# A change to a kernel

A Trainium2 kernel in raw Bass. Each change is traced through the code before it is run; then its result is given, and at the end why.

## The inputs

From the reference program:

~~~python
kernel_name = 'mk_decoder_postln_d2_seqx_r8_d99d10'
~~~

The reference program's inputs, by name, type and shape:

~~~text
x: float32 [64, 128, 128]
ctx_1024: float32 [64, 77, 128]
fside_BxSxS2_0: float32 [64, 128, 77]
mask_BxSxS2_ik1: int32 [64, 128, 77]
L0_attn_fw_Win: float32 [128, 512]
L0_attn_fw_convw: float32 [256, 4]
L0_attn_fw_convb: float32 [256]
L0_attn_fw_Wx: float32 [256, 40]
L0_attn_fw_Wdt: float32 [8, 256]
L0_attn_fw_bdt: float32 [256]
L0_attn_fw_Alog: float32 [256, 16]
L0_attn_fw_D: float32 [256]
L0_attn_fw_Wout: float32 [256, 128]
L0_attn_bw_Win: float32 [128, 512]
L0_attn_bw_convw: float32 [256, 4]
L0_attn_bw_convb: float32 [256]
L0_attn_bw_Wx: float32 [256, 40]
L0_attn_bw_Wdt: float32 [8, 256]
L0_attn_bw_bdt: float32 [256]
L0_attn_bw_Alog: float32 [256, 16]
L0_attn_bw_D: float32 [256]
L0_attn_bw_Wout: float32 [256, 128]
L0_attn_fwn_w: float32 [128]
L0_attn_fwn_b: float32 [128]
L0_attn_fin_w: float32 [128]
L0_attn_fin_b: float32 [128]
L0_attn_ff_W1: float32 [128, 256]
L0_attn_ff_b1: float32 [256]
L0_attn_ff_W2: float32 [256, 128]
L0_attn_ff_b2: float32 [128]
L0_xattn_wq_k: float32 [128, 128]
L0_xattn_wq_b: float32 [128]
L0_xattn_wk_k: float32 [128, 128]
L0_xattn_wk_b: float32 [128]
L0_xattn_wv_k: float32 [128, 128]
L0_xattn_wv_b: float32 [128]
L0_xattn_wo_k: float32 [128, 128]
L0_xattn_wo_b: float32 [128]
L0_ffn_ln1_g: float32 [128]
L0_ffn_ln1_b: float32 [128]
L0_ffn_ln2_g: float32 [128]
L0_ffn_ln2_b: float32 [128]
L0_ffn_wq: float32 [128, 128]
L0_ffn_bq: float32 [128]
L0_ffn_wk: float32 [128, 128]
L0_ffn_bk: float32 [128]
L0_ffn_wv: float32 [128, 128]
L0_ffn_bv: float32 [128]
L0_ffn_wo: float32 [128, 128]
L0_ffn_bo: float32 [128]
L0_ffn_gate_w: float32 [128, 8]
L0_ffn_gate_b: float32 [8]
L0_ffn_w1: float32 [8, 128, 512]
L0_ffn_b1: float32 [8, 512]
L0_ffn_w2: float32 [8, 512, 128]
L0_ffn_b2: float32 [8, 128]
L1_attn_Wq: float32 [128, 128]
L1_attn_Wk: float32 [128, 128]
L1_attn_Wv: float32 [128, 128]
L1_attn_Wo: float32 [128, 128]
L1_attn_qn_w: float32 [8]
L1_attn_kn_w: float32 [8]
L1_xattn_wq_w: float32 [128, 128]
L1_xattn_wq_b: float32 [128]
L1_xattn_wk_w: float32 [128, 128]
L1_xattn_wk_b: float32 [128]
L1_xattn_wv_w: float32 [128, 128]
L1_xattn_wv_b: float32 [128]
L1_xattn_wo_w: float32 [128, 128]
L1_xattn_wo_b: float32 [128]
L1_ffn_clip_x: float32 [1]
L1_ffn_clip_down: float32 [1]
L1_ffn_w_gate: float32 [352, 128]
L1_ffn_w_up: float32 [352, 128]
L1_ffn_w_down: float32 [128, 352]
~~~

## The kernel

This version passes the check below. Parts that the changes do not touch are left out, as marked.

~~~python
from contextlib import ExitStack
import numpy as np
import concourse.bass as bass
from concourse import mybir
F32 = mybir.dt.float32
BF16 = mybir.dt.bfloat16
I32 = mybir.dt.int32
ALU = mybir.AluOpType
ACT = mybir.ActivationFunctionType
AX = mybir.AxisListType
P = 128
B, S, D = 64, 128, 128
# ... lines 13 to 16 left out
GT = GB * S
# ... lines 18 to 49 left out
def attention(nc, const, banks, tag, x_in, x_out, wq, wk, wv, wo, scale, bq=None, bk=None, bv=None, bo=None,
# ... lines 51 to 83 left out
    with ExitStack() as st:
        def sb(name, shape, dt=F32):
            return st.enter_context(nc.sbuf_tensor(f"{tag}_{name}", shape, dt))
# ... lines 87 to 103 left out
        xT = sb("xT", [P, GT])
        cT = sb("cT", [P, kt]) if ctx is not None else xT
# ... lines 106 to 139 left out
        s_nmT = sem("max_rows"); s_st = sem("shifted", 4); s_e = sem("exp", 4)
# ... lines 141 to 256 left out
        def _(pe):
# ... lines 258 to 261 left out
            def prep(u, g, par):
# ... lines 263 to 274 left out
                if u == "q":
                    ins = pe.matmul(bankP[:], w[:, 0, :], xT[:], start=True, stop=True)
                if u == "k":
                    ins = pe.matmul(bankP[:, 0:kt], w[:, 1, :], cT[:], start=True, stop=True)
                if u in ("qt", "kt"):
                    for b in range(GB):
                        ins = pe.matmul(bankP[:, b * S:(b + 1) * S], xT[:, b * S:(b + 1) * S], w[:, 0 if u == "qt" else 1, :],
# ... lines 282 to 409 left out
        def _(act):
# ... lines 411 to 420 left out
            def prep(u, g, par):
                if u == "x":
                    evac(g, "x", xT[:], bankP[:])
# ... lines 424 to 446 left out
            def exp(b, lm, c):
# ... lines 448 to 462 left out
            def step(i, lb, c, live):
# ... lines 464 to 473 left out
                else:
                    k, chunk = turned_chunk(c)
                    if live(k):
                        exp(b - k, (lb - k) % 8, chunk)
# ... lines 478 to 823 left out
        def sb(name, shape, dt=F32):
            return st.enter_context(nc.sbuf_tensor(f"moe_{name}", shape, dt))
# ... lines 826 to 1238 left out
            run(0)
            with dve.Fori(1, QTURNS - 1) as i:
                run(i)
            run(QTURNS - 1, last=True)
            for k in range(LOADS):
                finish(0, k)
            with dve.Fori(1, NG // LOADS) as i:
                for k in range(LOADS):
                    finish(i, k)
        @block.gpsimd
        def _(pool):
            n = 0
            def then(ins):
                nonlocal n
                n += 1
                ins.then_inc(s_pool.sem, 1)
                pool.wait_ge(s_pool.sem, n)
            for e in range(E):
                then(pool.memset(rank[:, e:e + 1], float(E - e)))
            then(pool.memset(ones[:], 1.0))
            then(pool.memset(below[:], 1.0))
            then(pool.affine_select(out=below[:], in_=below[:], compare_op=ALU.is_gt, fill=0.0, base=0,
                                    pattern=[[1, P]], channel_multiplier=-1))
            then(pool.iota(full[:], [[P, TILES]], base=0, channel_multiplier=0, allow_small_or_imprecise_dtypes=True))
            then(pool.iota(number[:], [[1, SORTED]], base=0, channel_multiplier=0, allow_small_or_imprecise_dtypes=True))
            then(pool.iota(token[:].rearrange("p g b -> p (g b)"), [[P, TILES]], base=1, channel_multiplier=1, allow_small_or_imprecise_dtypes=True))
            then(pool.iota(spare[:].rearrange("p q b -> p (q b)"), [[P, SORTED]], base=B * S + 1, channel_multiplier=1, allow_small_or_imprecise_dtypes=True))
            then(pool.memset(go_on[:], 1.0))
            then(pool.memset(go_on[:, :, 0:1], 0.0))
            then(pool.memset(zero[:], 0.0))
            pool.sem_inc(s_set.sem, 1)
            def powers(s_in, s_mid_, s_out, g, l):
                pool.wait_ge(s_in.sem, s_in.at(g + 1))
                pool.sem_inc(s_step, 1)
                pool.tensor_tensor(scl[:, g, 0, :], nv[:, l, 0, :], half_pow[:, 0:GB], ALU.pow).then_inc(s_mid_.sem, 1)
                pool.wait_ge(s_mid_.sem, s_mid_.at(g + 1))
                pool.sem_inc(s_step, 1)
                pool.tensor_tensor(scl[:, g, 1, :], scl[:, g, 0, :], nv[:, l, 1, :], ALU.mult).then_inc(s_out.sem, 1)
            with pool.Fori(0, TURNS) as i:
                for l in range(2):
                    g = 2 * i + l
                    powers(s_var, s_pw, s_pow, g, l)
                    pool.wait_ge(s_x[l].sem, s_x[l].at(i + 1))
                    pool.sem_inc(s_step, 1)
                    pool.tensor_tensor(flat(xs[:, g]), flat(xs[:, g]), flat(x1s[:, g]), ALU.add).then_inc(s_add.sem, 1)
            pool.wait_ge(s_zero.sem, 16 * GB)
            with pool.Fori(0, TURNS) as i:
                for l in range(2):
                    pool.wait_ge(s_ix.sem, s_ix.at(2 * i + l + 1))
                    pool.sem_inc(s_step, 1)
                    pool.wait_ge(s_hs.sem, s_hs.at(2 * i + l + 1))
                    pool.sem_inc(s_step, 1)
                    for b in range(GB):
                        pool.indirect_dma_start(rows_in, bass.IndirectOffsetOnAxis(ix[:, l, b:b + 1], 0), hs[:, l, b, :], None).then_inc(s_sc[l].sem, 16)
            with pool.Fori(0, QTURNS) as i:
                for l in range(2):
                    pool.wait_ge(s_to.sem, s_to.at(2 * i + l + 1))
                    pool.sem_inc(s_step, 1)
                    for b in range(GB):
                        pool.wait_ge(s_ye.sem, s_ye.at(GB * (2 * i + l) + b + 1))
                        pool.sem_inc(s_step, 1)
                        pool.indirect_dma_start(results, bass.IndirectOffsetOnAxis(ixo[:, l, b:b + 1], 0), ye[:, l, b, :], None).then_inc(s_sy[l].sem, 16)
            def add(i, k):
                g = LOADS * i + k
                pool.wait_ge(s_co[k].sem, s_co[k].at(i + 1))
                pool.sem_inc(s_step, 1)
                pool.tensor_tensor(flat(xs[:, g]), flat(xs[:, g]), flat(x1s[:, g]), ALU.add).then_inc(s_fin[0].sem, 1)
            def close(i, first=False):
                for k in range(0, LOADS, 2):
                    add(i, k)
                    for l in range(2):
                        if not first or k:
                            powers(s_fvar, s_fpw, s_fpow, LOADS * i + k - 2 + l, l)
            close(0, first=True)
            with pool.Fori(1, NG // LOADS) as i:
                close(i)
            for l in range(2):
                powers(s_fvar, s_fpw, s_fpow, NG - 2 + l, l)
def mamba(nc, const, banks, x, y, a):
    DI, NS, RANK, CK, NC = 256, 16, 8, 4, 2
# ... lines 1319 to 1325 stand in the diff
    FAR = 1e28
    A_MIN = 1e-25
    ident, half_pow = const["ident"], const["half_pow"]
    pre = ("fw_", "bw_")
    def par_(name):
        return a["L0_attn_" + name]
    ORDER = {6: (["xT", "o", "c1", "z1", "dt0", "m0"], ["xT", "c1", "z1", "dt0", "o"]),
             7: (["c0", "z0", "xd", "dt1", "yT", "m1"], ["f", "c0", "z0", "xd", "dt1"])}
    PREP, FF = ("xT", "c0", "c1", "z0", "z1", "xd", "dt0", "dt1"), ("yT", "m0", "m1", "f")
    def happens(g, d, name):
        if name in PREP:
            return 2 * g + d < 2 * NG - 1
        return g >= 1 or (name == "o" and d == 1)
    place = {}
    for k in (6, 7):
        n = 0
        for name in ORDER[k][1]:
            if name in PREP:
                place[-1, 1, name] = (k, n)
                n += 1
        for g in range(NG + 1):
            for d in range(2):
                for name in ORDER[k][d]:
                    if happens(g, d, name) and not (g == NG and d == 1 and name == "o"):
                        place[g, d, name] = (k, n)
                        n += 1
    def use(g, d, name):
        if isinstance(g, int):
            return place[g, d, name]
        k, n = place[1, d, name]
        return k, n + (g - 1) * (len(ORDER[k][0]) + len(ORDER[k][1]))
    def use_first(name):
        return place[-1, 1, name]
    PE_AT = ({0: ["xT"], 1: ["c0:0"], 2: ["c0:1", "o:0", "c0:2"], 7: ["o:1", "c0:3"], 8: ["o:2"], 10: ["z0"], 11:
              ["c1:0", "c1:1", "c1:2", "c1:3"], 14: ["z1", "xd:0", "xd:1"], 17: ["dt0"], 18: ["dt1"], 21: ["yT:0"],
              22: ["yT:1"], 24: ["m0"], 27: ["m1"]},
             {0: ["f:0", "xT"], 1: ["f:1", "c1:0"], 2: ["c0:0"], 3: ["c1:1", "c1:2"], 6: ["c0:1"], 7: ["c1:3"], 8:
              ["c0:2"], 9: ["c0:3"], 12: ["z0"], 14: ["z1", "xd:0", "xd:1"], 16: ["dt0"], 17: ["dt1"], 21: ["o:0"],
              23: ["o:1", "o:2"]})
    ACT_AT = ({1: ["xT"], 12: ["c0"], 13: ["o"], 14: ["z0"], 16: ["o_norm", "c1"], 18: ["z1"], 19: ["xd"], 21: ["dt0"], 25:
               ["dt1", "exp", "yT"], 27: ["log"], 28: ["move"], 29: ["m1"], 31: ["m0"]},
              {2: ["xT"], 3: ["f"], 8: ["f_norm"], 12: ["c1"], 14: ["c0"], 15: ["f_out"], 16: ["z0"], 18: ["z1",
               "xd"], 22: ["dt0"], 23: ["dt1"], 24: ["exp"], 26: ["log", "o"], 28: ["move"], 31: ["o_norm"]})
    DVE_AT = ({0: ["y"], 11: ["o_stats"], 14: ["z0", "u"], 15: ["z0_read"], 17: ["z1"], 18: ["z1_read"], 22: ["rest"], 23:
               ["e"], 29: ["lo"], 30: ["dtu"]},
              {2: ["y", "f_stats"], 8: ["f_affine"], 13: ["u", "z0"], 14: ["z0_read"], 15: ["z1"], 16: ["z1_read"], 21: ["rest"],
               22: ["e"], 25: ["o_stats"], 28: ["dtu"], 29: ["lo"]})
    POOL_AT = ({4: ["gated"], 15: ["o_pow"], 31: ["dt", "far"]},
               {8: ["f_pow"], 13: ["out_pow"], 14: ["gated"], 26: ["dt"], 30: ["o_pow"], 31: ["far"]})
    LAST = ("y", "gated", "o", "o_stats", "o_pow", "o_norm")
    def side(at, g, d, k):
        for what in at[d].get(k, []):
            name = what.split(":")[0]
            kind = name if name in PREP else ("o" if name in LAST else ("f" if name[0] == "f" and name != "far" else name))
            if kind in ("u", "z0_read", "z1_read", "move", "exp", "log", "rest", "lo", "e", "dtu", "dt", "far"):
                kind = "xT"
            if kind == "out_pow":
                kind = "f"
            if not isinstance(g, int) or happens(g, d, kind):
                yield what
    with ExitStack() as st:
        def sb(name, shape, dt=F32):
            return st.enter_context(nc.sbuf_tensor(f"m_{name}", shape, dt))
        def sem(name, per=1):
            return Count(nc.alloc_semaphore(f"m_{name}"), per)
        Bd = nc.dram_tensor("m_B", (2, NS, GT), F32, kind="Internal").ap()
        flip = sb("flip", [P, P])
        selC = sb("selC", [CROW + NS, NS, P], BF16)
        win = sb("win", [P, 2, 2 * DI])
        wck = sb("wck", [P, 2, CK, DI])
        cb = sb("cb", [P, 2, NC])
        wx = sb("wx", [P, 2, NC, XM])
        wdt = sb("wdt", [RANK, 2, DI])
        bdt = sb("bdt", [P, 2, NC])
        A = sb("A", [P, 2, NC, NS])
        Dp = sb("Dp", [P, 2, NC])
        wo = sb("wo", [P, 2, NC, D])
        nw = sb("nw", [P, 3])
        fin = sb("fin", [P, 2, D])
        w1 = sb("w1", [P, DI])
        b1 = sb("b1", [P, NC])
        w2 = sb("w2", [P, NC, D])
        yTb = sb("yTb", [P, GT])
        xg = sb("xg", [P, 2, GB, D])
        xTp = sb("xTp", [P, GB, PADS + S])
        cc = sb("cc", [P, NC, GT])
        tu = sb("tu", [P, NC, GT])
        tz = sb("tz", [P, NC, GT])
        one = sb("one", [P, 1])
        u = sb("u", [P, 2, NC, GT])
        sz = sb("sz", [P, 2, NC, GT])
        xd = sb("xd", [XM, GT])
        ch_hi = sb("C_hi", [CROW + NS, GT], BF16)
        ch_r = sb("C_rest", [CROW + NS, GT])
        ch_mid = sb("C_mid", [CROW + NS, GT], BF16)
        Cs = sb("Cs", [CROW + NS, 2, GT], BF16)
        Bb = sb("Bb", [P, 2, NS, GT])
# ... lines 1423 to 1429 stand in the diff
        md = sb("md", [P, NC, GT])
        ff = sb("ff", [P, GB, D])
        xo = sb("xo", [P, 2, GB, D])
        ost = sb("ost", [P, 3, GB, 8])
        ovar = sb("ovar", [P, 3, 4, GB])
        s_w = sem("weights"); s_set = sem("setup"); s_A = sem("rates"); s_x = sem("x_loaded", 16)
        s_store = [sem(f"stored{l}", 16) for l in range(2)]
        s_pb = {k: sem(f"side{k}_written") for k in (6, 7)}
        s_pf = {k: sem(f"side{k}_read") for k in (6, 7)}
        s_u = sem("u"); s_tz = [sem(f"tanh_gate{c}") for c in range(NC)]; s_sz = sem("gate", 2); s_xd = sem("xd")
        s_cc = sem("conv", 2)
        s_hi = sem("C_hi"); s_rest = sem("C_rest"); s_mid = sem("C_mid"); s_Cs = sem("C_lo"); s_Csh = sem("C_moved")
        s_Bd = sem("B_stored", 16); s_Bb = [sem(f"B_spread{d}", 16) for d in range(2)]
        s_ab = sem("abs", 4); s_z = sem("exp_abs"); s_w1 = sem("one_plus"); s_ln = sem("log"); s_e = sem("correction")
        s_d1 = sem("log_corrected"); s_dr = sem("dt_raw"); s_dtu = sem("dtu"); s_dt = sem("dt")
        s_C = sem("C_spread", NS); s_dA = sem("decay", SL); s_dB = sem("input", SL); s_h = sem("state", SL)
        s_hC = sem("state_C", SL); s_ya = sem("summed", SL); s_yd = sem("y_D", 2); s_yz = sem("y_gated")
        s_var = [sem(f"var{n}") for n in range(3)]
        s_pw = [sem(f"pow{n}") for n in range(3)]
        s_pow = [sem(f"norm_scales{n}") for n in range(3)]
        s_nrm = sem("normed"); s_yT = sem("sum_turned"); s_md = sem("relu", 2); s_ff = sem("ff_normed"); s_xr = [sem(f"residual_loaded{l}", 16) for l in range(2)]; s_o = sem("out")
        s_dve = nc.alloc_semaphore("m_dve_done"); s_pool = nc.alloc_semaphore("m_pool_setup")
        s_act = nc.alloc_semaphore("m_act_setup"); s_step = nc.alloc_semaphore("m_passed")
        NW = 2 * 12 + 6
# ... lines 1454 to 1460 stand in the diff
                turn(0, first=True)
                with eng.Fori(1, TURNS - 1) as i:
                    turn(i)
                turn(TURNS - 1, last=True)
            return run
        @block.sync
        def _(sp):
            def load_w(dst, src):
                sp.dma_start(dst, src).then_inc(s_w.sem, 16)
            def row(t, n):
                return t.rearrange("(a d) -> a d", a=1).to_broadcast([n, t.shape[0]])
            sp.dma_start(xg[:, 0], x_g[0]).then_inc(s_x.sem, 16)
            for d in range(2):
                W = lambda n: par_(pre[d] + n)
                load_w(win[:, d, :], W("Win"))
                load_w(convw[:, d * CK * DI:(d + 1) * CK * DI], row(W("convw").rearrange("c k -> (c k)"), P))
                load_w(cb[:, d, :], W("convb"))
                for lo, n, at in ((0, RANK, 0), (RANK, NS, BROW), (RANK + NS, NS, CROW)):
                    sp.wait_ge(s_set.sem, s_set.at(1))
                    load_w(wx[:, d, :, at:at + n], W("Wx").rearrange("(c p) j -> p c j", p=P)[:, :, lo:lo + n])
                load_w(wdt[:, d, :], W("Wdt"))
                load_w(bdt[:, d, :], W("bdt"))
                load_w(A[:, d], W("Alog").rearrange("(c p) s -> p c s", p=P))
                load_w(Dp[:, d, :], W("D"))
                load_w(wo[:, d], W("Wout").rearrange("(c p) j -> p c j", p=P))
                load_w(nw[:, d:d + 1], par_(("fwn_w", "fwn_b")[d]).rearrange("(p a) -> p a", a=1))
            for n, t in enumerate(("fin_w", "fin_b")):
                load_w(fin[:, n, :], row(par_(t), P))
            load_w(w1[:], par_("ff_W1"))
            load_w(b1[:], par_("ff_b1"))
            load_w(w2[:], par_("ff_W2").rearrange("(c p) j -> p c j", p=P))
            load_w(nw[:, 2:3], par_("ff_b2").rearrange("(p a) -> p a", a=1))
            def spread_B(n, g, d):
                sp.wait_ge(s_xd.sem, s_xd.at(n + 1))
                sp.sem_inc(s_step, 1)
                sp.wait_ge(s_dB.sem, s_dB.at(n - 1))
                sp.dma_start(Bd[d], xd[BROW:BROW + NS, :]).then_inc(s_Bd.sem, 16)
                sp.wait_ge(s_Bd.sem, s_Bd.at(n + 1))
                sp.dma_start(Bb[:, d].rearrange("p s t -> p (s t)"),
                             Bd[d].rearrange("s t -> (s t)").rearrange("(a n) -> a n", a=1).to_broadcast([P, NS * GT])).then_inc(s_Bb[d].sem, 16)
            def store(g, l):
                sp.wait_ge(s_o.sem, s_o.at(g + 1))
                sp.sem_inc(s_step, 1)
                sp.dma_start(o_g[g], xo[:, l]).then_inc(s_store[l].sem, 16)
            def load(g, l):
                sp.wait_ge(s_nrm.sem, s_nrm.at(2 * g - 2))
                sp.sem_inc(s_step, 1)
                sp.dma_start(xg[:, l], x_g[g]).then_inc(s_x.sem, 16)
            def residual(g, l, turn):
                sp.wait_ge(s_store[l].sem, s_store[l].at(turn))
                sp.sem_inc(s_step, 1)
                sp.dma_start(xo[:, l], x_g[g]).then_inc(s_xr[l].sem, 16)
            def turn(i, first=False, last=False):
                for l in range(2):
                    g = 2 * i + l
                    spread_B(2 * g + 1, g, 1)
                    if not (first and not l):
                        residual(g - 1, 1 - l, i if l else i - 1)
                    if not (last and l):
                        load(g + 1, 1 - l)
                    if not (first and not l):
                        store(g - 1, 1 - l)
                    if not (last and l):
                        spread_B(2 * g + 2, g + 1, 0)
            sp.wait_ge(s_A.sem, s_A.at(2))
            spread_B(0, 0, 0)
            schedule(turn)(sp)
            residual(NG - 1, 1, TURNS - 1)
            store(NG - 1, 1)
            for l in range(2):
                sp.wait_ge(s_store[l].sem, TURNS * 16)
        @block.tensor
        def _(pe):
            pe.wait_ge(s_w.sem, 16 * NW)
            pe.wait_ge(s_A.sem, s_A.at(2))
            pe.wait_ge(s_set.sem, s_set.at(2))
            def piece(at, what, n, g, l, d):
                name, _, part = what.partition(":")
                part = int(part or 0)
                k, m = at(name)
# ... lines 1541 to 1545 left out
                if name == "xT":
# ... lines 1547 to 1550 left out
                if name in ("c0", "c1"):
                    if part == 0:
                        pe.wait_ge(s_pf[6].sem, s_pf[6].at(at("xT")[1] + 1))
# ... lines 1554 to 1556 left out
                if name in ("z0", "z1"):
                    ins = pe.matmul(o, win[:, d, DI + c * P:DI + (c + 1) * P], xTp[:, :, PADS:], start=True, stop=True)
                if name == "xd":
# ... lines 1560 to 1562 left out
                if name in ("dt0", "dt1"):
                    pe.wait_ge(s_xd.sem, s_xd.at(n + 1))
                    ins = pe.matmul(o, wdt[:, d, c * P:(c + 1) * P], xd[0:RANK, :], start=True, stop=True)
# ... lines 1566 to 1575 left out
                if name == "yT":
# ... lines 1577 to 1583 left out
                if name in ("m0", "m1"):
                    pe.wait_ge(s_yT.sem, s_yT.at(g + 1))
                    ins = pe.matmul(o, w1[:, c * P:(c + 1) * P], yT[:], start=True, stop=True)
# ... lines 1587 to 1632 left out
            for what in ("xT", "c1:0", "c1:1", "c1:2", "c1:3", "c0:0", "c0:1", "c0:2", "c0:3", "z0", "z1", "xd:0", "xd:1", "dt0", "dt1"):
# ... lines 1634 to 1637 left out
            for d, names in ((0, ("o:0", "o:1", "o:2", "yT:0", "yT:1", "m0", "m1")), (1, ("f:0", "f:1"))):
# ... lines 1639 to 1641 left out
        def _(act):
# ... lines 1643 to 1655 left out
            def prep(at, n, d, what):
# ... lines 1657 to 1660 left out
                if what == "xT":
                    o, free = src("xT")
                    act.activation(xTp[:, :, PADS:], o.rearrange("p (b t) -> p b t", b=GB), ACT.Copy).then_inc(free, 1)
                if what in ("c0", "c1"):
# ... lines 1665 to 1669 left out
                if what in ("z0", "z1"):
# ... lines 1671 to 1674 left out
                if what == "xd":
                    o, free = src("xd")
# ... lines 1677 to 1679 left out
                    act.activation(xd[:], o[0:XM, :], ACT.Copy)
                    act.activation(ch_hi[CROW:, :], o[CROW:CROW + NS, :], ACT.Copy).then_inc(s_hi.sem, 1)
                    act.activation(Cs[0:NS, d, :], o[CROW:CROW + NS, :], ACT.Copy).then_inc(free, 1)
                    act.wait_ge(s_pf[7].sem, s_pf[7].at(at("xd")[1] + 1))
                    act.sem_inc(s_xd.sem, 1)
                if what == "move":
# ... lines 1686 to 1688 left out
                if what in ("dt0", "dt1"):
# ... lines 1690 to 1697 left out
                if what == "exp":
# ... lines 1699 to 1702 left out
                if what == "log":
# ... lines 1704 to 1715 left out
            def forward(at, g, l, what):
                if what == "f_norm":
                    normed(ff, ff, 1, g).then_inc(s_ff.sem, 1)
                    return
                if what == "f_out":
# ... lines 1721 to 1724 left out
                if what == "yT":
                    act.activation(yTb[:], banks[k], ACT.Identity, scale=nw[:, 0:1], bias=nw[:, 2:3])
                    act.activation(yT[:], banks[k], ACT.Identity, scale=nw[:, 0:1], bias=nw[:, 1:2]).then_inc(s_pf[k].sem, 1)
# ... lines 1728 to 1737 left out
            def decay(n, d, k):
# ... lines 1739 to 1741 left out
                act.wait_ge(s_h.sem, s_h.at(n, k + 1 - AHEAD))
                act.activation(decays[k % AHEAD], dt[:, d, c, :], ACT.Exp, scale=A[:, d, c, s:s + 1]).then_inc(s_dA.sem, 1)
            def work(at, what, g, l, d):
                if what == "o":
                    output(at, g if d else g - 1, 1 - d)
                elif what == "o_norm":
# ... lines 1748 to 1752 left out
            def unit(g, l, d):
                for k in range(SL):
                    decay(2 * g + d, d, k)
                    for what in side(ACT_AT, g, d, k):
# ... lines 1757 to 1761 left out
            for what in ("xT", "c1", "c0", "z0", "z1", "xd", "move", "dt0", "dt1", "exp", "log"):
                prep(use_first, 0, 0, what)
            schedule(turn)(act)
            for d, names in ((0, ("o", "o_norm", "yT", "m0", "m1")), (1, ("f", "f_norm", "f_out"))):
# ... lines 1766 to 1768 left out
        def _(dve):
            def prep(v, ch, at, n, d, what):
                if what == "u":
                    v.wait_ge(s_cc.sem, s_cc.at(n + 1))
                    v.wait_ge(s_pf[6].sem, s_pf[6].at(at("c1")[1] + 1))
                    v.wait_ge(s_pf[7].sem, s_pf[7].at(at("c0")[1] + 1))
                    v.wait_ge(s_yd.sem, s_yd.at(n - 1))
                    v.scalar_tensor_tensor(u[:, d], tu[:], 1.0, cc[:], ALU.add, ALU.mult).then_inc(s_u.sem, 1)
                if what in ("z0", "z1"):
# ... lines 1778 to 1787 left out
                if what == "rest":
# ... lines 1789 to 1792 left out
                    v.tensor_tensor(ch_r[c, :], xd[c, :], ch_hi[c, :], ALU.subtract).then_inc(s_rest.sem, 1)
# ... lines 1794 to 1842 left out
            def scan(v, n, d, k):
                v.wait_ge(s_dA.sem, s_dA.at(n, k + 1))
                v.wait_ge(s_dB.sem, s_dB.at(n, k + 1))
                v.tensor_tensor_scan(h[:, k % RING, :], decays[k % AHEAD], h[:, k % RING, :], 0.0, ALU.mult, ALU.add).then_inc(s_h.sem, 1)
# ... lines 1847 to 1851 left out
            def prologue(v, ch):
# ... lines 1853 to 1863 left out
                for what in ("u", "z0", "z0_read", "z1", "z1_read", "rest", "lo", "e", "dtu"):
# ... lines 1865 to 1967 left out
def quantized(nc, const, banks, x, y, a):
# ... lines 1969 to 1976 left out
    with ExitStack() as st:
        def sb(name, shape, dt=F32):
            return st.enter_context(nc.sbuf_tensor(f"q_{name}", shape, dt))
# ... lines 1980 to 2006 left out
        xT = sb("xT", [P, 2, GT], BF16)
# ... lines 2008 to 2054 left out
        def _(pe):
# ... lines 2056 to 2079 left out
            def gate_up(g, par):
                pe.wait_ge(s_xT.sem, s_xT.at(g + 1))
                for c in range(IC):
                    pe.wait_ge(s_h.sem, s_h.at(g - 1, c + 1))
                    pe.matmul(banks[2 + 2 * c], wT[:, c, :], xT[:, par, :], start=True, stop=True)
                    pe.matmul(banks[3 + 2 * c], wT[:, IC + c, :], xT[:, par, :], start=True, stop=True).then_inc(s_gu.sem, 1)
# ... lines 2086 to 2114 left out
        def _(act):
# ... lines 2116 to 2123 left out
            def copied(g, par):
                act.wait_ge(s_xt.sem, s_xt.at(g + 1))
                act.wait_ge(s_gu.sem, s_gu.at(g - 1))
                act.activation(xT[:, par, :], bankAb[:, 0:GT], ACT.Copy).then_inc(s_xT.sem, 1)
# ... lines 2128 to 2374 left out
        banks = [st.enter_context(nc.psum_tensor(f"bank{n}", [P, 512], F32))[:] for n in range(8)]
# ... lines 2376 to 2419 left out
~~~

## The check

Each version is built for the chip and then run in the instruction-level simulator with its race detector on. The run must end, and the outputs must be finite and agree with the reference within bounds. A version can fail by a data race, a semaphore race, a deadlock, NaN or inf, wrong values, a read of memory that it has not written, or a refusal by the build. The simulator fills memory that was never written with NaN and refuses most reads of bytes that still belong to an earlier tile.

## Change 1, to the kernel above

~~~diff
--- before.py
+++ after.py
@@ -1319,7 +1319,7 @@
     SL = NS * NC
     RING = 8
     LAG = 2
-    AHEAD = 4
+    AHEAD = 2
     TURNS = NG // 2
     PADS = CK - 1
     BROW, CROW, XM = 32, 64, 96
@@ -1423,7 +1423,6 @@
         dt = sb("dt", [P, 2, NC, GT])
         dtu = sb("dtu", [P, 2, NC, GT])
         h = sb("h", [P, RING, GT])
-        dA = sb("dA", [P, AHEAD - 2, GT])
         yd = sb("yd", [P, NC, GT])
         nrm = sb("nrm", [P, 2, GB, D])
         yT = sb("yT", [P, GT])
@@ -1454,7 +1453,7 @@
         x_g, o_g = [t.rearrange("(g b) t d -> g t b d", b=GB) for t in (x, y)]
         turned_by = (ident, flip)
         convw = Bb[:, 0, 0:4, :].rearrange("p a t -> p (a t)")
-        decays = (banks[0], dA[:, 0, :], banks[1], dA[:, 1, :])
+        decays = (banks[0], banks[1])
         block = st.enter_context(nc.Block())
         def schedule(turn):
             def run(eng):
~~~

### Trace

1. Hunk one sets `AHEAD` from 4 to 2. Hunk two removes the SBUF tensor `dA`, two slots of `[P, GT]`. Hunk three makes `decays` `(banks[0], banks[1])` in place of four slots. The printed users are `decay` on ScalarE, with its wait on `s_h`, and `scan` on VectorE.

2. Slot indices. Both users take `decays[k % AHEAD]`, which gives 0, 1, 0, 1, and the tuple has two entries, so no index leaves it. `dA` appears in no other printed line (`s_dA` is a semaphore). SBUF use only shrinks.

3. Are the operands legal? ScalarE writes fp32 to PSUM and the scan takes `decays` from PSUM and `h` from SBUF, so it has one PSUM tensor input. The Trainium skill's PSUM page allows at most one such input for VectorE. Legal.

4. Is a decay overwritten while it is read? `act.wait_ge(s_h.sem, s_h.at(n, k + 1 - AHEAD))` becomes `at(n, k - 1)`. Decay k=5 writes bank 1 after four scans, 0 to 3, have completed; scan 3 was the last reader of bank 1. At k=31 the bound is 30 scans, and scan 29 read bank 1. Across units, SL = 32 is even, so parity continues: decay 0 of unit n waits for 32n-1, that is, through scan 30 of unit n-1, which read bank 0. In unit 0 the first bounds are -1 and 0.

5. Can ScalarE write a bank while VectorE reads it? Decay k may overlap only scan k-1, which uses the other bank. The PSUM page names a collision per bank and quadrant, so different banks close this. The read in scan k waits for `s_dA.at(n, k + 1)`, so the data is written first.

6. Progress is the remaining question. `unit` on ScalarE runs `decay(2 * g + d, d, k)` first and then the side items of `ACT_AT` at k. ScalarE is a strict FIFO, so a side item at slot j cannot run until decay j has passed its wait: formerly j-3 scans, now j-1 scans of that unit.

7. Does VectorE wait at slot k for a ScalarE item at a later slot j? With each scan k issued before the side items of slot k, VectorE has at most k+1 scans completed there. The wait is satisfiable if j-1 <= k+1, so j <= k+2. Formerly j <= k+4. The loop body of the VectorE unit is left out.

8. Compare the tables, d=0. `u` at VectorE slot 14 waits `s_cc.at(n + 1)` and reads `tu` and `cc`; `c1` on ScalarE is at slot 16, so j = k+2, just met. `e` at 23 against `exp` at 25 is also k+2. `z0` is 14 against 14, and `z1` 17 against 18. These pass, with no room left for `u` and `e`.

9. Compare d=1. `u` at 13 against `c0` at 14 is k+1. `z0` is at VectorE slot 13 and at ScalarE slot 16: j = k+3. `z1` is 15 against 18: k+3 again.

10. Does VectorE's `z0` need ScalarE's `z0`? Both bodies are left out. The names show the direction: `s_tz` is `tanh_gate{c}`, `tz` holds the tanh, and `s_sz` is `gate` with two increments. Tanh is a ScalarE function; VectorE's part then forms `sz`, as `u` is formed from `tu`. So VectorE `z0` should wait for `s_tz[0]` from ScalarE slot 16.

11. Run it at g=0, d=1, unit n=1. VectorE at slot 13 has completed 32 + 14 = 46 scans. ScalarE decay 16 waits for `s_h.at(1, 15)` = 47. Scan 14, the 47th, is behind `z0` on VectorE; `z0` is behind decay 16 on ScalarE. With `AHEAD` 4 the bound was `at(1, 13)` = 45, which slot 13 satisfies. This fits tables laid out for the deeper lookahead.

12. Could GpSimd or TensorE break the ring? Neither increments `s_h`; only `scan` does in the printed lines. Nothing else can raise 46 to 47.

13. Weighing: bank reuse and operand legality hold. The shortened lookahead closes a circular wait between ScalarE decay 16 and VectorE `z0` in unit 1, on every schedule, provided that the unseen `z0` body waits for the tanh and that scans are not issued ahead of their side slot. The forecast is a hang there.

Verdict before the run: it deadlocks (chance of passing: 17 in 100).

### Result

The version deadlocked.

~~~text
DeadlockException: Deadlock detected!
simulate(): machine quiescent with 12 timeline(s) still parked — deadlock:
  Core 0: DVE waits for ACT, ACT waits for DVE.
  The program has branches, so an instruction said to be still to come may never run.
  Core 0: DVE is stuck at I-5031 (EventSemaphore, just before kernel.py:1781): m_tanh_gate0 (Sem112) is 2 and must be >= 3. ACT I-2892 (Activation, kernel.py:1673) would add 1, but comes 2 instructions after I-2889, where ACT is stuck; 9 more instructions would add to it.
  Core 0: ACT is stuck at I-2889 (Activation, kernel.py:1742): m_state (Sem137) is 46 and must be >= 47. DVE I-5035 (TensorScalarPtr, kernel.py:1845) would add 1, but comes 3 instructions after I-5031, where DVE is stuck; 337 more instructions would add to it.
  Core 0: SP is stuck at I-145 (EventSemaphore, just before kernel.py:1496): m_xd (Sem115) is 2 and 
~~~

## Trying a fix

Steps 9 to 11 found it: DVE waits for `m_tanh_gate0` >= 3, ACT for `m_state` >= 47 at 46. ACT's `z0` and `z1` need slots 15 and 17. PE's `yT` at 21 likely waits for ACT's `dt1` at 25, so it moves to 23.

~~~diff
--- before.py
+++ after.py
@@ -1358,6 +1358,6 @@
         return place[-1, 1, name]
     PE_AT = ({0: ["xT"], 1: ["c0:0"], 2: ["c0:1", "o:0", "c0:2"], 7: ["o:1", "c0:3"], 8: ["o:2"], 10: ["z0"], 11:
-              ["c1:0", "c1:1", "c1:2", "c1:3"], 14: ["z1", "xd:0", "xd:1"], 17: ["dt0"], 18: ["dt1"], 21: ["yT:0"],
-              22: ["yT:1"], 24: ["m0"], 27: ["m1"]},
+              ["c1:0", "c1:1", "c1:2", "c1:3"], 14: ["z1", "xd:0", "xd:1"], 17: ["dt0"], 18: ["dt1"],
+              23: ["yT:0", "yT:1"], 24: ["m0"], 27: ["m1"]},
              {0: ["f:0", "xT"], 1: ["f:1", "c1:0"], 2: ["c0:0"], 3: ["c1:1", "c1:2"], 6: ["c0:1"], 7: ["c1:3"], 8:
               ["c0:2"], 9: ["c0:3"], 12: ["z0"], 14: ["z1", "xd:0", "xd:1"], 16: ["dt0"], 17: ["dt1"], 21: ["o:0"],
@@ -1365,5 +1365,5 @@
     ACT_AT = ({1: ["xT"], 12: ["c0"], 13: ["o"], 14: ["z0"], 16: ["o_norm", "c1"], 18: ["z1"], 19: ["xd"], 21: ["dt0"], 25:
                ["dt1", "exp", "yT"], 27: ["log"], 28: ["move"], 29: ["m1"], 31: ["m0"]},
-              {2: ["xT"], 3: ["f"], 8: ["f_norm"], 12: ["c1"], 14: ["c0"], 15: ["f_out"], 16: ["z0"], 18: ["z1",
+              {2: ["xT"], 3: ["f"], 8: ["f_norm"], 12: ["c1"], 14: ["c0"], 15: ["f_out", "z0"], 17: ["z1"], 18: [
                "xd"], 22: ["dt0"], 23: ["dt1"], 24: ["exp"], 26: ["log", "o"], 28: ["move"], 31: ["o_norm"]})
     DVE_AT = ({0: ["y"], 11: ["o_stats"], 14: ["z0", "u"], 15: ["z0_read"], 17: ["z1"], 18: ["z1_read"], 22: ["rest"], 23:
~~~

Decay 15 of unit 1 needs 46 scans, which VectorE has completed at slot 13; decay 17 needs 48, met at slot 15. The order of side items on each engine stays, so bank use counts stay. The new risk is a left-out wait that ties a TensorE or GpSimd item to a late ScalarE slot, first seen once g is 1. The printed tables leave no other gap above two slots, so a pass is likely. Chance of passing: 77 in 100.

The patched version passed the check.

The pass confirms that ScalarE's `z0` at slot 15 and `z1` at slot 17 cure the ring while `AHEAD = 2` stays; it was not run on a chip. Each gap is now exactly two slots, so no room is left. The `yT` hunk was a guess at left-out waits, and no run tested it alone, so its need is unproven. It gives up the earlier places of `yT:0` and `yT:1`, at 21 and 22.

## Why change 1 failed

The deciding rule is slot arithmetic plus in-order issue: the Trainium skill's PSUM page calls the ScalarE and VectorE queues strict FIFO. VectorE's item at slot k may need a ScalarE item no later than slot k + `AHEAD`. The old lookahead of four allowed a gap of four slots, which protected the three-slot gaps of "z0" and "z1" for d=1. A chip would hang too; this was not run there.

The trace in hindsight. The forecast was right. Step 11 decided it, and its numbers hold; step 9 found the slot gap. Steps 7 and 10 rested on left-out lines: that scan k precedes the side items of slot k, and that VectorE's "z0" waits for `s_tz[0]`. The message settles both for the slot where it stopped. The bank reuse of steps 4 and 5 stands in the patched version, which keeps `AHEAD = 2`. The gap of three for "z1" (15 against 18) was not reached in the failing run; the patched version has 15 against 17, which the bound just allows.

To carry over. When a lookahead between two in-order engines is shortened, compare each consumer's slot with its producer's slot across the per-slot side tables.
